# A change to a kernel

A Trainium2 kernel in raw Bass. Each change is traced through the code before it is run; then its result is given, and at the end why.

## The inputs

From the reference program:

~~~python
kernel_name = 'mk_xattn_ffn_d2_seqx_r4_5add20'
~~~

The reference program's inputs, by name, type and shape:

~~~text
x: float32 [4, 512, 256]
ctx_1024: float32 [4, 512, 256]
L0_xattn_W_diff: float32 [256, 256]
L0_xattn_b_diff: float32 [256]
L0_xattn_ln_g: float32 [256]
L0_xattn_ln_b: float32 [256]
L0_xattn_W1: float32 [1024, 256]
L0_xattn_b1: float32 [1024]
L0_xattn_W2: float32 [256, 1024]
L0_xattn_b2: float32 [256]
L0_ffn_W_in: float32 [256, 256]
L0_ffn_b_in: float32 [256]
L0_ffn_W_gate: float32 [256, 8]
L0_ffn_b_gate: float32 [8]
L0_ffn_W1: float32 [8, 256, 1024]
L0_ffn_b1: float32 [8, 1024]
L0_ffn_W2: float32 [8, 1024, 256]
L0_ffn_b2: float32 [8, 256]
L0_ffn_W_out: float32 [256, 256]
L0_ffn_b_out: float32 [256]
L1_xattn_Wq: float32 [256, 256]
L1_xattn_bq: float32 [256]
L1_xattn_Wk: float32 [256, 256]
L1_xattn_bk: float32 [256]
L1_xattn_Wv: float32 [256, 256]
L1_xattn_bv: float32 [256]
L1_xattn_Wo: float32 [256, 256]
L1_xattn_bo: float32 [256]
L1_ffn_w_red: float32 [256, 16]
L1_ffn_wg: float32 [8, 16]
L1_ffn_W1: float32 [8, 256, 512]
L1_ffn_b1: float32 [8, 512]
L1_ffn_W2: float32 [8, 512, 256]
L1_ffn_b2: float32 [8, 256]
~~~

## The kernel

This version passes the check below. Parts that the changes do not touch are left out, as marked.

~~~python
import numpy as np
import concourse.bass as bass
from concourse import mybir
from contextlib import ExitStack
F32 = mybir.dt.float32
F32R = mybir.dt.float32r
F16 = mybir.dt.float16
I32 = mybir.dt.int32
U32 = mybir.dt.uint32
ALU = mybir.AluOpType
ACT = mybir.ActivationFunctionType
AX = mybir.AxisListType
NB, TB, P, D = 4, 4, 128, 256
NT = NB * TB
S = 512
E = 8
TOK = 256
SUB = TOK // P
N0 = (2 * NT * P + E * (TOK - 1)) // TOK
N1 = (NT * P + E * (TOK - 1)) // TOK
H0, H1 = 1024, 512
NH, HD = 16, 16
WS = 64.0
# ... lines 24 to 26 left out
class Queue:
# ... lines 28 to 35 left out
    def last(self):
        return (self.sem, self.n)
# ... lines 38 to 57 left out
class Buf:
    def __init__(self, ap, rel=None):
        self.ap, self.rel = ap[(slice(None),) * len(ap.shape)], rel or []
class Ring:
    def __init__(self, aps):
        self.bufs, self.at = [Buf(a) for a in aps], 0
    def take(self):
        b = self.bufs[self.at % len(self.bufs)]
        self.at += 1
        return b
def build(nc, a, out, stop=4):
    ctx = ExitStack()
    with ctx:
        base = [nc.sbuf_base + (-nc.sbuf_base) % 64]
        names = [0]
        def at(off, shape, dt=F32):
            names[0] += 1
            return nc.alloc_sbuf_tensor_at(f"t{names[0]}", shape, dt, offset=off)
# ... lines 76 to 80 left out
        class Zone:
            def __init__(self, start, length):
                self.start, self.end, self.at = start, start + length, start
            def __call__(self, *shape, dt=F32):
                t = at(self.at, list(shape), dt)
                self.at += size(shape, dt)
                assert self.at <= self.end, (shape, self.at - self.end)
                return t
            def reset(self):
                self.at = self.start
        class Zones:
            def __init__(self, *zones):
                self.zones = zones
            def __call__(self, *shape, dt=F32):
                n = size(shape, dt)
                for z in self.zones:
                    if z.at + n <= z.end:
                        return z(*shape, dt=dt)
                raise AssertionError(("no room", shape, [z.end - z.at for z in self.zones]))
        def sem(name):
            return ctx.enter_context(nc.semaphore(name))
        K = 1024
        b0 = base[0]
        PZ = Zone(b0, 40 * K)
        WA = Zone(PZ.end, 20 * K)
        SZ = Zone(WA.end, 19 * K)
        MZ = Zone(SZ.end, 128 * K)
        assert MZ.end <= nc.sbuf_usable_end, (MZ.end, nc.sbuf_usable_end)
        T = Queue(sem("s_pe"))
        V = Queue(sem("s_dve"))
        A = Queue(sem("s_act"))
        G = Queue(sem("s_pool"))
        Y = Queue(None)
        chans = {}
        def dma(q, name, o, i, *waits):
            if name not in chans:
                chans[name] = [sem("d_" + name), 0]
            c = chans[name]
            c[1] += 16
            s, v = c[0], c[1]
            q(lambda e: e.dma_start(o, i).then_inc(s, 16), *waits, inc=False)
            return (s, v)
        def everyone():
            return [T.last(), V.last(), A.last(), G.last()] + [(c[0], c[1]) for c in chans.values()]
        PB = [ctx.enter_context(nc.psum_tensor(f"pb{i}", [128, 1024], F32)) for i in range(4)]
        def banks(ids):
            return Ring([PB[i // 2][:, i % 2 * 512:i % 2 * 512 + 512] for i in ids])
        def pairs(ids):
            return Ring([PB[i][:, :] for i in ids])
        def held(rings, toks):
            for r in rings:
                for b in r.bufs:
                    b.rel = toks
        X = PZ(128, NT, D)
# ... lines 135 to 142 left out
        bin_ = PZ(128, D)
# ... lines 144 to 146 left out
        Wqkv = PZ(128, 4, 2, D)
# ... lines 148 to 164 left out
        def load_x(b):
            tx[b] = dma(Y, f"x{b}", X[:, 4 * b:4 * b + 4, :], xv[b])
# ... lines 167 to 174 left out
        def loads_a():
            dma(Y, "wa", WdT[:, :, :], a["WdT"])
            dma(Y, "wa", W1T[:, :, :], a["W1T"])
            return dma(Y, "wa", W2T[:, :, :], a["W2T"])
        def loads_b():
            dma(Y, "wb", Win[:, :, :], a["Win"])
            dma(Y, "wb", bin_[:, :], bcast("L0_ffn_b_in"))
            dma(Y, "wb", Wg[:, :, :], a["Wg"])
            dma(Y, "wb", bgate[:, :], bcast("L0_ffn_b_gate"))
            dma(Y, "wb", U[:, :], a["U"])
            dma(Y, "wb", io8[:, :], a["io8"])
            dma(Y, "wb", ioj[:, :], a["ioj"])
            dma(Y, "wb", Wout[:, :, :], a["Wout"])
            return dma(Y, "wb", b1m[:, :], a["b1m0"])
# ... lines 189 to 192 left out
        def vtt(o, x, y, op, *w, q=None):
            return (q or V)(lambda e: e.tensor_tensor(o, x, y, op), *w)
        def vstt(o, x, s, y, o0, o1, *w):
            return V(lambda e: e.scalar_tensor_tensor(out=o, in0=x, scalar=s, in1=y, op0=o0, op1=o1), *w)
        def vcopy(o, i, *w):
            return V(lambda e: e.tensor_copy(o, i), *w)
# ... lines 199 to 209 left out
        def rsqrt(v, n, tmp, *w, parts=128):
            y, i1, t1, hv = (tmp[0:parts, k * n:(k + 1) * n] for k in range(4))
            c = V(lambda e: e.tensor_single_scalar(i1.bitcast(I32), v.bitcast(I32), 1, ALU.logical_shift_right), *w)
            vts(hv, v, -0.5, None, ALU.mult, ALU.bypass)
            c = V(lambda e: e.tensor_scalar(y.bitcast(I32), i1.bitcast(I32), -1.0, float(0x5f3759df), ALU.mult, ALU.add), c)
            for _ in range(4):
                c = vtt(t1, y, hv, ALU.mult, c)
                c = vtt(t1, t1, y, ALU.mult, c)
                c = vstt(y, t1, 1.5, y, ALU.add, ALU.mult, c)
            return y, c
        def ln_stats(tiles, zone, *w):
            n = len(tiles)
            st, mv, ve, tmp = zone(128, n, 6), zone(128, n, 2), zone(128, n), zone(128, 4 * n)
            for i, t in enumerate(tiles):
                wi = w[0][i] if isinstance(w[0], list) and len(w[0]) == n and len(w) == 1 else list(w)
                s = V(lambda e, i=i, t=t: e.bn_stats(st[:, i, :], t), wi)
            for i in range(n):
                g = V(lambda e, i=i: e.bn_aggr(mv[:, i, :], st[:, i, :]), s)
            c = vts(ve[:, :], mv[:, :, 1], 1e-5, None, ALU.add, ALU.bypass, g)
            y, c = rsqrt(ve[:, :], n, tmp[:, :], c)
            return [(mv[:, i, 0:1], y[:, i:i + 1]) for i in range(n)], c
        def weave(*gens):
            gens = [g for g in gens if g is not None]
            while gens:
                for g in list(gens):
                    if next(g, gens) is gens:
                        gens.remove(g)
        def beside(main, *sides, drain=True):
            due = [0.0] * len(sides)
            for _ in main:
                for i, (side, rate) in enumerate(sides):
                    due[i] += rate
                    while due[i] >= 1:
                        due[i] -= 1
                        next(side, None)
            for side, _ in sides:
                weave(side if drain else None)
        def pause(n):
            for _ in range(n):
                yield
        def chain(*gens):
            for g in gens:
                yield from g
        def keep(g, box):
# ... lines 254 to 272 stand in the diff
        def transpose4(ring, tiles, evac, *w):
            k = ring.take()
            for i, t in enumerate(tiles):
                tok = tr(k.ap[:, i * 128:(i + 1) * 128], t, ident[:, :], k.rel, ld["ident"], *w, inc=i == len(tiles) - 1)
            tok = evac(k.ap, tok)
            k.rel = [tok]
            return tok
        def pre(b):
            ct, q = CT[b % 2], Q[b % 3]
            tc = dma(Y, f"c{b % 2}", ct.ap[:, :, 0:D], cv[b], ct.rel)
            sc, tk = ln_stats([X[:, 4 * b + t, :] for t in range(4)], LNZ, tx[b])
            for t in range(4):
                tq = vts(q.ap[:, t, :], X[:, 4 * b + t, :], *sc[t], ALU.subtract, ALU.mult, tk, q.rel)
            yield from pause(2)
            sums, r = LNZ(128, 8), LNZ(128, 24)
            for t in range(4):
                th = act(TC.ap[:, t, :], ct.ap[:, t, 0:D], ACT.Tanh, tc, TC.rel, accum=sums[:, 4 + t:5 + t])
            for t in range(4):
                th = act(TQ.ap[:, t, :], q.ap[:, t, :], ACT.Tanh, tq, TQ.rel, accum=sums[:, t:t + 1])
            yield from pause(3)
            c = vts(r[:, 0:8], sums[:, :], 0.499, 128.0 + 1e-8, ALU.mult, ALU.add, th)
            c = V(lambda e: e.reciprocal(r[:, 0:8], r[:, 0:8]), c)
            vts(r[:, 8:16], r[:, 0:8], 0.499, None, ALU.mult, ALU.bypass, c)
            c = vts(r[:, 16:24], r[:, 0:8], 0.5, None, ALU.mult, ALU.bypass, c)
            yield
            for src, dst, o in ((TQ, LQ, 0), (TC, LC, 4)):
                for t in range(4):
                    tl = act(dst.ap[:, t, :], src.ap[:, t, :], ACT.Ln, c, dst.rel,
                             scale=r[:, 8 + o + t:9 + o + t], bias=r[:, 16 + o + t:17 + o + t])
            yield from pause(3)
            for src, o in ((TQ, 0), (TC, 4)):
                for t in range(4):
                    tp = vts(src.ap[:, t, :], src.ap[:, t, :], r[:, 8 + o + t:9 + o + t], r[:, 16 + o + t:17 + o + t],
                             ALU.mult, ALU.add, tl)
            tr_ = vtt(LQ.ap[:, :, :], LQ.ap[:, :, :], LC.ap[:, :, :], ALU.subtract, tl, q=G)
            td = vtt(TQ.ap[:, :, :], TQ.ap[:, :, :], TC.ap[:, :, :], ALU.subtract, tp)
            TC.rel, LC.rel = [td], [tr_]
            yield from pause(3)
            for c in range(2):
                e1 = transpose4(bT, [TQ.ap[:, t, c * 128:(c + 1) * 128] for t in range(4)],
# ... lines 313 to 324 left out
        def s_exp(b):
            s = st[b]
            for mc in range(4):
                k = bS.take()
                for c in range(2):
                    tok = mm(k.ap, LT[b % 2].ap[:, c, mc * 128:(mc + 1) * 128], DT[b % 2].ap[:, c, :], c == 0, c == 1,
                             s["e"], k.rel, inc=c == 1)
                te = act(ET[b % 2].ap[:, mc, :], k.ap, ACT.Exp, tok, ET[b % 2].rel, scale=-1.0 / 16)
                k.rel = [te]
                yield
            DT[b % 2].rel = LT[b % 2].rel = [tok]
            s["te"] = te
        def rest(b):
# ... lines 338 to 373 left out
            sc, tk = ln_stats([q.ap[:, t, :] for t in range(4)], LNZ, tf)
            z = UZ[b % 2]
            for t in range(4):
                tz = vts(z.ap[:, t, :], q.ap[:, t, :], *sc[t], ALU.subtract, ALU.mult, tk, z.rel)
            tfb = vtt(q.ap[:, :, :], q.ap[:, :, :], b2a.unsqueeze(1).to_broadcast([128, 4, D]), ALU.add, tz, q=G)
            yield
            for c in range(2):
                eh = transpose4(bT, [z.ap[:, t, c * 128:(c + 1) * 128] for t in range(4)],
                                lambda k, tok, c=c: vts(HT[b % 2].ap[:, c, :], k, pp[:, c:c + 1], pp[:, 2 + c:3 + c],
                                                        ALU.mult, ALU.add, tok, HT[b % 2].rel), tz)
            z.rel = [T.last()]
            s["eh"], s["tfb"] = eh, tfb
            yield
        def mlp(b):
            s, q = st[b], Q[b % 3]
            gts = []
            for hc in range(8):
                k, g = bS.take(), GT.take()
                for c in range(2):
                    tok = mm(k.ap, W1T[:, c, hc * 128:(hc + 1) * 128], HT[b % 2].ap[:, c, :], c == 0, c == 1, s["eh"],
                             k.rel, inc=c == 1)
                tg = act(g.ap, k.ap, ACT.Gelu, tok, g.rel, bias=pp[:, 4 + hc:5 + hc])
                k.rel = [tg]
                gts.append((g, tg))
                yield
            HT[b % 2].rel = [tok]
            to = []
            for t in range(4):
                k = bY.take()
                for hc in range(8):
                    g, tg = gts[hc]
                    tok = mm(k.ap[:, 0:D], g.ap[:, t * 128:(t + 1) * 128], W2T[:, hc, :], hc == 0, hc == 7, tg, k.rel,
                             inc=hc == 7)
                    if t == 3:
                        g.rel = [(T.sem, T.n + (hc < 7))]
                o = vtt(q.ap[:, t, :], k.ap[:, 0:D], q.ap[:, t, :], ALU.add, tok, s["tfb"])
                k.rel = [o]
                to.append(o)
                yield
            sc, tk = ln_stats([q.ap[:, t, :] for t in range(4)], LNZ, to)
            z = XB[0]
            for t in range(4):
                tz = vts(z.ap[:, t, :], q.ap[:, t, :], *sc[t], ALU.subtract, ALU.mult, tk, z.rel)
            q.rel = [tz]
            tm = vtt(z.ap[:, :, :], z.ap[:, :, :], lng.unsqueeze(1).to_broadcast([128, 4, D]), ALU.mult, tz)
# ... lines 419 to 425 stand in the diff
        vd = nc.dram_tensor("vd", (NB, 128, 4, NH, 64), F16, kind="Internal").ap()
        tkd, tvd = {}, {}
        def project(ring, hl, src, wi, bi, c, *w):
            k = ring.take()
            for kk in range(2):
                tok = mm(k.ap, Wqkv[:, wi, kk, c * 128:(c + 1) * 128], src[:, kk, :], kk == 0, kk == 1, *w, k.rel, t_wc if wi == 1 else t_wd,
                         inc=kk == 1)
            hi = hl.ap[:, 0, :]
            th = act(hi, k.ap, ACT.Identity, tok, hl.rel, t_wp, bias=pp[:, bi + c:bi + c + 1])
            tl = vstt(hl.ap[:, 1, :], k.ap, pp[:, bi + c:bi + c + 1], hi.bitcast(F32), ALU.add, ALU.subtract, th, hl.rel)
            k.rel = [tl]
            return th, tl
        ctts = {}
        def kv_load(b):
            ct = KVC.take()
            ctts[b] = ct, dma(Y, f"ctt{b % 2}", ct.ap, a["ctxT"][b], ct.rel)
        def kv(b):
            ct, tct = ctts[b]
            for c in range(2):
                hl = KHL.take()
                th, tl = project(bS, hl, ct.ap, 1, 14, c, tct)
                tw = dma(G, f"kw{c}", kd[b].rearrange("q p c n -> p q c n")[:, :, c, :], hl.ap.bitcast(F32), th, tl)
                tkd[b] = tkd.get(b, []) + [tw]
                hl.rel = [tw]
                yield
            for t in range(4):
                k, f = bY.take(), VF.take()
                for kk in range(2):
                    tok = mm(k.ap[:, 0:D], ct.ap[:, kk, t * 128:(t + 1) * 128], Wqkv[:, 2, kk, :], kk == 0, kk == 1,
                             tct, k.rel, t_wc, inc=kk == 1)
                c = vstt(f.ap, k.ap[:, 0:D], VS, bv64[:, :], ALU.mult, ALU.add, tok, t_bv, f.rel)
                k.rel = [c]
                fv = f.ap.rearrange("p (h d) -> p h d", d=16)
                th = acopy(VAB.ap[:, t, :, 0:16], fv, c, VAB.rel, t_va)
                tl = vtt(VAB.ap[:, t, :, 32:48], fv, VAB.ap[:, t, :, 0:16], ALU.subtract, th)
                f.rel = [tl]
                yield
            ct.rel = [tok]
            if b + 2 < NB:
# ... lines 465 to 471 stand in the diff
        VF = Ring([gz(128, D) for _ in range(2)])
        bv64 = gz(128, D)
        t_wp = loads_p()
# ... lines 475 to 500 stand in the diff
            Y(lambda e: e.wait_ge(*t), inc=False)
        def emit():
            block = ctx.enter_context(nc.Block())
            @block.sync
            def _(eng):
                Y.play(eng)
            @block.gpsimd
            def _(eng):
                G.play(eng)
            @block.scalar
            def _(eng):
                A.play(eng)
            @block.vector
            def _(eng):
                V.play(eng)
# ... lines 516 to 540 stand in the diff
                ahead.append((s, dma(Y, f"{tag}{ring.at % len(ring.bufs)}", s.ap, src[:, r[i]], s.rel, *w)))
            for i in range(len(ring.bufs) - 1):
                fetch(i)
            yield
            for i in range(len(r)):
# ... lines 546 to 552 stand in the diff
                    fetch(i + len(ring.bufs) - 1)
                yield
            return toks
        def routing(ns, idx, nt_max, zone, *w):
            O = [zone(128, NT, E) for _ in range(ns)]
            M = O[0] if ns == 1 else zone(128, NT, E)
            C = [zone(128, NT, E) for _ in range(2)]
            tot, tmp = zone(128, NT, E), zone(128, NT, E)
            sm, smi, cmp, tef = zone(128, 6, E), zone(128, E), zone(1, nt_max, E), zone(1, nt_max)
            tei = [zone(1, nt_max) for _ in range(3)]
            pf, pi = zone(128, ns, NT), zone(128, ns, NT)
            io = io8[:, :].unsqueeze(1).to_broadcast([128, NT, E])
            for s in range(ns):
                c = vtt(O[s][:, :, :], io, idx[:, s, :].unsqueeze(2).to_broadcast([128, NT, E]), ALU.is_equal, *w)
            if ns == 2:
                c = vtt(M[:, :, :], O[0][:, :, :], O[1][:, :, :], ALU.add, c)
            m2 = M[:, :, :].rearrange("p t e -> p (t e)")
            k1, k2 = bY.take(), bY.take()
            mm(k1.ap[:, 0:128], U[:, :], m2, True, True, c, k1.rel, *w)
            tp = mm(k2.ap[:, 0:128], ones[:, :], m2, True, True, k2.rel, t_oneset, inc=True)
            c = vcopy(tot[:, :, :], k2.ap[:, 0:128].rearrange("p (t e) -> p t e", e=E), tp)
            k2.rel = [c]
            cur = tot
            for i, sh in enumerate((1, 2, 4, 8)):
                nx = C[i % 2]
                vcopy(nx[:, 0:sh, :], cur[:, 0:sh, :], c)
                c = vtt(nx[:, sh:, :], cur[:, sh:, :], cur[:, 0:NT - sh, :], ALU.add, c)
                cur = nx
            V(lambda e: e.tensor_scalar(smi[:, :].bitcast(I32), cur[:, NT - 1, :], float(TOK - 1), None, ALU.add, ALU.bypass), c)
            c = V.last()
            c = V(lambda e: e.tensor_single_scalar(smi[:, :].bitcast(I32), smi[:, :].bitcast(I32), 8, ALU.logical_shift_right), c)
            c = vcopy(sm[:, 0, :], smi[:, :].bitcast(I32), c)
            p = 0
            for i, sh in enumerate((1, 2, 4)):
                vcopy(sm[:, i + 1, 0:sh], sm[:, p, 0:sh], c)
                c = vtt(sm[:, i + 1, sh:], sm[:, p, sh:], sm[:, p, 0:E - sh], ALU.add, c)
                p = i + 1
            vtt(sm[:, 4, :], sm[:, 3, :], sm[:, 0, :], ALU.subtract, c)
            ce = vtt(cmp[:, :, :], sm[0:1, 3, :].unsqueeze(1).to_broadcast([1, nt_max, E]),
# ... lines 592 to 622 left out
        def experts(zone, buf, obuf, n, HC, W, func, b1m, b2m, tei, tag, *w):
# ... lines 624 to 640 left out
            def load(j):
                x = xr.take()
                td = dma(Y, f"{tag}x{xr.at % 2}", x.ap, bv_[j], x.rel, *w)
# ... lines 644 to 656 left out
            for j in range(n):
# ... lines 658 to 662 left out
                for g in range(HC // 2):
# ... lines 664 to 675 left out
                    for h2 in range(2):
                        hc = 2 * g + h2
                        ta = A(lambda e, m=m, k=k, h2=h2, hc=hc, j=j: e.activation(
                            m.ap[:, h2, :], k.ap[:, h2 * TOK:(h2 + 1) * TOK], func,
                            bias=b1m[:, bass.ds(regs["a", j] + hc, 1)], scale=1.0 / WS), tok, m.rel)
                    k.rel = [ta]
                    h, l = mh.take(), ml.take()
                    th = vcopy(h.ap, m.ap, ta, h.rel)
                    tl = vtt(l.ap, m.ap, h.ap, ALU.subtract, th, l.rel)
                    m.rel = [tl]
                    mids.append((h, l, tl))
# ... lines 687 to 690 left out
                for s in range(SUB):
                    k = bD.take()
                    i, last = 0, HC * 3 - 1
                    for hc in range(HC):
                        h, l, tl = mids[hc // 2]
                        for src, ww in ((h, W.w2h), (l, W.w2h), (h, W.w2l)):
                            tok = T(lambda e, k=k, src=src, hc=hc, s=s, ww=ww, i=i, j=j, last=last: e.matmul(
                                k.ap[:, 0:D], src.ap[:, hc % 2, s * 128:(s + 1) * 128],
                                ww[:, bass.ds(regs["t", j] + hc * D, D)], start=i == 0, stop=i == last),
                                tl, k.rel, W.t2, inc=i == last)
                            i += 1
                    tv = V(lambda e, o2=o2, k=k, s=s, j=j: e.scalar_tensor_tensor(
                        out=o2.ap[:, s, :], in0=k.ap[:, 0:D], scalar=1.0 / WS,
                        in1=b2m[:, bass.ds(regs["v", j], D)], op0=ALU.mult, op1=ALU.add), tok, o2.rel)
                    k.rel = [tv]
                for h, l, tl in mids:
                    h.rel = l.rel = [tok]
                to = dma(Y, f"{tag}o{ob.at % 2}", ov_[j], o2.ap, tv)
                o2.rel = [to]
                tout = ([tout] if tout else []) + [to] if j >= n - 2 else None
            return [t for t in flat(tout)]
        def gather(obuf, pi, s, t, dst, name, *w):
            chans.setdefault(name, [sem("d_" + name) if name not in chans else chans[name][0], 0])
            ch = chans[name]
            ch[1] += 16
            G(lambda e: e.indirect_dma_start(
                out=dst, out_offset=None, in_=obuf,
# ... lines 718 to 775 stand in the diff
                    tok = mm(k.ap[:, t * E:(t + 1) * E], ht4[:, c2, t * 128:(t + 1) * 128], Wg[:, c2, :], c2 == 0, c2 == 1,
                             ev, t_wb, k.rel, inc=c2 == 1)
            HT_.rel = [tok]
            lg = lgz[:, 4 * b:4 * b + 4, :]
            c = vtt(lg, k.ap[:, 0:4 * E].rearrange("p (t e) -> p t e", e=E), bgate[:, :].unsqueeze(1).to_broadcast([128, 4, E]),
                    ALU.add, tok)
            k.rel = [c]
            for t in range(4):
                tt = 4 * b + t
                cm = V(lambda e, tt=tt: e.max(top[:, tt, :], lgz[:, tt, :]), c)
            for t in range(4):
                tt = 4 * b + t
# ... lines 788 to 816 stand in the diff
        GB = Ring([cz(128, 2, D)[:, :, :] for _ in range(NG)])
        MO = Ring([cz(128, 4, D) for _ in range(1)])
        MT = Ring([cz(128, 2, S) for _ in range(2)])
        bT, bY = banks([4, 5]), banks([6, 7])
        held((GB, MO, MT, bT, bY), bar)
        def combine(b):
            mo, mt = MO.take(), MT.take()
            gs = []
            for t in range(4):
                tt = 4 * b + t
                g = GB.take()
                for s in range(2):
                    tg = gather(obuf0, pi0, s, tt, g.ap[:, s, :], f"g0{GB.at % NG}", te0, g.rel)
                gs.append((g, tg))
            yield
            for t in range(4):
                tt = 4 * b + t
                g, tg = gs[t]
                c = act(mo.ap[:, t, :], g.ap[:, 0, :], ACT.Copy, tg, tw, mo.rel, scale=ww[:, 0, tt:tt + 1])
                c = vstt(mo.ap[:, t, :], g.ap[:, 1, :], ww[:, 1, tt:tt + 1], mo.ap[:, t, :], ALU.mult, ALU.add, c)
# ... lines 837 to 839 left out
            for c2 in range(2):
                ev = transpose4(bT, [mo.ap[:, t, c2 * 128:(c2 + 1) * 128] for t in range(4)],
                                lambda k, tok: acopy(mt.ap[:, c2, :], k, tok, mt.rel), c)
            mo.rel = [T.last()]
            yield
            for t in range(4):
                k = bY.take()
                for c2 in range(2):
                    tok = mm(k.ap[:, 0:D], mt.ap[:, c2, t * 128:(t + 1) * 128], Wout[:, c2, :], c2 == 0, c2 == 1, ev, k.rel,
                             t_wb, inc=c2 == 1)
                tx2 = vtt(X[:, 4 * b + t, :], k.ap[:, 0:D], X[:, 4 * b + t, :], ALU.add, tok, txo[b])
# ... lines 851 to 854 left out
            st[b]["x2"] = tx2
# ... lines 856 to 860 left out
        def qprep(b, *w):
            s = st3[b]
            sc, tk = ln_stats([X[:, 4 * b + t, :] for t in range(4)], LZ, *w)
# ... lines 864 to 877 left out
            for c2 in range(2):
                hl = QHL.take()
                th, tl = project(bX, hl, xt.ap, 0, 12, c2, ev)
# ... lines 881 to 885 left out
        def load_qk(b, which, half=None):
            s, sl = st3[b], slice(0, 8) if half is None else slice(4 * half, 4 * half + 4)
            first, half = half is None, half or 0
            if which == "q":
                dv = QS[b % 2][:, :, :].bitcast(F32)
                src, order, tok, rel = qd[b], (0, 0, 1), s["qd"], qrel[b % 2, half]
            else:
                dv = KS[b % 2][:, :, :].bitcast(F32).rearrange("p (s j) n -> p j s n", j=2)
                src, order, tok, rel = kd[b], (0, 1, 0), tkd[b], krel[b % 2, half]
# ... lines 895 to 937 left out
        def attend(b, share):
            s, va = st3[b], VA[b % 2]
            cxv = CX.ap.rearrange("p a n -> p (a n)").rearrange("p (t h d) -> p t h d", t=4, h=NH)
            pend, late, box = [], [], {"n": 0}
# ... lines 942 to 960 left out
            def norm(at, g, o, ev):
# ... lines 962 to 965 left out
                kv = k.ap.rearrange("p (t j x) -> p t j x", t=4, j=2)
# ... lines 967 to 973 left out
            def split(n, e32, eh, el, t32, th, h, kp):
                if th is None:
                    th = vcopy(eh.ap, e32.ap, t32, eh.rel)
                tl = vtt(el.ap, e32.ap, eh.ap, ALU.subtract, th, t32, el.rel, q=V if n % 8 in share[1] else G)
# ... lines 978 to 980 left out
            for h in range(NH):
                for kp in range(2):
# ... lines 983 to 988 left out
                    kv = k.ap.rearrange("p (i n) -> p i n", i=2)
                    t32 = act(e32.ap, kv, ACT.Exp, tok, e32.rel, t_ln, scale=0.25, bias=ebias[:, 0:1])
                    if n % 8 in share[0]:
                        th = None
                        k.rel = [t32]
                    else:
                        th = act(eh.ap, kv, ACT.Exp, tok, eh.rel, scale=0.25, bias=ebias[:, 0:1])
# ... lines 996 to 1011 left out
            s["tail"] = tail(b, pend, late, av, norm)
        def tail(b, pend, late, av, norm):
# ... lines 1014 to 1017 left out
            VA[b % 2].rel = [T.last()]
            yield from pause(2)
            while late:
                tx_ = norm(*late.pop(0))
            yield from pause(GAP + 1)
            cx = CX.ap.rearrange("p a n -> p (a n)").rearrange("p (t d) -> p t d", t=4)
            ct = XTR.take()
            for c2 in range(2):
                ev = transpose4(bX, [cx[:, t, c2 * 128:(c2 + 1) * 128] for t in range(4)],
                                lambda k, tok: acopy(ct.ap[:, c2, :], k, tok, ct.rel), tx_)
                yield from pause(GAP)
            CX.rel = [T.last()]
            for t in range(4):
                k = bX.take()
                for c2 in range(2):
                    tok = mm(k.ap[:, 0:D], ct.ap[:, c2, t * 128:(t + 1) * 128], Wqkv[:, 3, c2, :], c2 == 0, c2 == 1, ev, t_wd,
                             k.rel, inc=c2 == 1)
                tx2 = vtt(X[:, 4 * b + t, :], k.ap[:, 0:D], X[:, 4 * b + t, :], ALU.add, tok, s["txb"])
                k.rel = [tx2]
                yield from pause(2)
            ct.rel = [tok]
            s["x"] = tx2
        MZ.reset()
        QS = [MZ(128, 8, S, dt=F32R) for _ in range(2)]
        KS = [MZ(128, NH, S, dt=F32R) for _ in range(2)]
        VA = [Buf(MZ(128, 4, NH, 64, dt=F16), bar) for _ in range(2)]
        EZ = Zones(Zone(WA.start, 18 * K), Zone(SZ.start, 16 * K))
        E32 = Ring([EZ(128, 2, S) for _ in range(3)])
        EH = Ring([EZ(128, 2, S, dt=F16) for _ in range(LAG + 2)])
        EL = Ring([EZ(128, 2, S, dt=F16) for _ in range(LAG + 1)])
        LZ = Zone(bin_off, K)
        MT_off, QHL_off, CX_off = WA.start + 18 * K, MZ.at, MZ.at + 4 * K
        QHL = Ring([MZ(128, 2, S, dt=F32R) for _ in range(1)])
# ... lines 1051 to 1057 stand in the diff
        OS = Ring([at(Win_off, [128, S]), at(Wout_off, [128, S])])
        held((QHL, XTR, RC, RD), bar)
        krel, qrel = {}, {}
        tz = V(lambda e: e.memset(MT_.ap[32:33, :].bitcast(F32), 0.0), bar)
        t1row = V(lambda e: e.memset(MT_.ap[64:65, :].bitcast(F32), 1.0), bar)
        t_ln = V(lambda e: e.memset(ebias[:, :], LNES), bar)
        def clear(i, q):
            qrel[i, 0] = qrel[i, 1] = [q(lambda e: e.memset(QS[i][:, :, :].bitcast(F32), 0.0), bar)]
            t0 = q(lambda e: e.memset(KS[i][:, :, :].bitcast(F32), 0.0), bar)
            for j in range(2):
                t0_ = dma(Y, f"one{i}", KS[i][64 * j + 48:64 * j + 49, :, :].bitcast(F32).rearrange(
                    "o (p j) n -> o p j n", j=2)[:, :, j, :],
                    MT_.ap[64:65, :].bitcast(F32).unsqueeze(1).to_broadcast([1, 8, S]), t0, t1row)
            krel[i, 0] = krel[i, 1] = [t0_]
            load_qk(i, "k")
            weave(load_v(i))
        bX, bM = banks([0]), banks([1, 2, 3])
        held((bX, bM), bar)
        st3 = {b: {} for b in range(NB)}
# ... lines 1077 to 1080 left out
        first, second = combine(0), combine(1)
        next(first)
        next(second)
        clear(0, V)
        weave(first)
        weave(qprep(0, st[0]["x2"]))
        load_qk(0, "q")
        def others():
            yield from second
            for b in range(2, NB):
                yield from combine(b)
            clear(1, G)
            yield from qprep(1, st[1]["x2"])
# ... lines 1094 to 1101 stand in the diff
        b1m1, wgT, wgt = BZ(128, 32), BZ(16, E), BZ(E, 64)
        lgz1, top1, idxu1, idxf1 = BZ(128, NT, E), BZ(128, NT, 8), BZ(128, NT, 8), BZ(128, 1, NT)
        scr, pi_keep1, tei_keep1 = BZ(128, NT), BZ(128, 1, NT), [BZ(1, N1) for _ in range(3)]
        exz = BZ(128, NT, E)
        HL1 = at(MZ.start, [128, NT, 2 * D], F16)
        WZ = Zone(KS_off, 64 * K)
        W1 = Weights(WZ, E * 2 * H1, E * 2 * H1)
        SR1 = Ring([at(VA_off + 4 * K * i, [128, CH]) for i in range(2)])
        XT1, XR1 = Buf(at(QHL_off, [128, 2, S])), Buf(at(MT_off, [16, S]))
# ... lines 1111 to 1117 stand in the diff
            y, c = rsqrt(wgt[:, 16:17], 1, wgt[:, 20:24], c, parts=E)
            c = vtt(wgt[:, 17:18], wgt[:, 16:17], y, ALU.mult, c)
            c = vts(wgt[:, 17:18], wgt[:, 17:18], 1e-4, None, ALU.max, ALU.bypass, c)
            c = V(lambda e: e.reciprocal(wgt[:, 18:19], wgt[:, 17:18]), c)
            c = vts(wgt[:, 32:48], wg8[:, :], wgt[:, 18:19], None, ALU.mult, ALU.bypass, c)
            k = bM.take()
            tok = tr(k.ap[0:16, 0:E], wgt[:, 32:48], ident[0:E, 0:E], c, k.rel, inc=True)
            t_wg = vcopy(wgT[:, :], k.ap[0:16, 0:E], tok)
            k.rel = [t_wg]
            return t_wg
        def gate(b):
            xn, xt, xr = XN_, XT1, XR1
            sc, tk = ln_stats([X[:, 4 * b + t, :] for t in range(4)], BZ, st3[b]["x"])
            for t in range(4):
                c = vts(xn.ap[:, t, :], X[:, 4 * b + t, :], *sc[t], ALU.subtract, ALU.mult, tk, xn.rel)
            yield from pause(GAP)
            hs = HL1[:, 4 * b:4 * b + 4, :]
            tc_ = acopy(hs[:, :, 0:D], xn.ap, c, bar3)
            for c2 in range(2):
                ev = transpose4(bM, [xn.ap[:, t, c2 * 128:(c2 + 1) * 128] for t in range(4)],
                                lambda k, tok: acopy(xt.ap[:, c2, :], k, tok, xt.rel), c)
                yield from pause(GAP)
            tl = vtt(hs[:, :, D:2 * D], xn.ap, hs[:, :, 0:D], ALU.subtract, tc_, q=G)
            xn.rel = [T.last(), tl]
# ... lines 1142 to 1148 left out
            yield from pause(GAP)
# ... lines 1150 to 1154 left out
            c = vcopy(lgz1[:, 4 * b:4 * b + 4, :], k.ap[:, 0:4 * E].rearrange("p (t e) -> p t e", e=E), tok)
# ... lines 1156 to 1171 left out
        bM, bS = banks([2, 3]), pairs([2, 3])
        held((*bO, bM, bS, E32, EH, EL, OS), everyone())
        for b in range(NB):
            if 1 <= b < NB - 1:
                load_half(b + 1, 1)
            last = b + 1 == NB and stop > 3
# ... lines 1178 to 1194 left out
        bar = everyone()
# ... lines 1196 to 1199 left out
        for _ in range(LAG):
# ... lines 1201 to 1204 left out
        bY = banks([4, 5, 6, 7])
        held((bY,), bar)
        cis, hls = [st[b]["i"] for b in range(NB)], [st[b]["hl"] for b in range(NB)]
# ... lines 1208 to 1214 left out
        pi1, tei1, te1, tpos = positions(1, rr, 4)
# ... lines 1216 to 1281 left out
~~~

## The check

Each version is built for the chip and then run in the instruction-level simulator with its race detector on. The run must end, and the outputs must be finite and agree with the reference within bounds. A version can fail by a data race, a semaphore race, a deadlock, NaN or inf, wrong values, a read of memory that it has not written, or a refusal by the build. The simulator fills memory that was never written with NaN and refuses most reads of bytes that still belong to an earlier tile. The race detector takes semaphore waits and drains, with what follows from them, as order. Queue order serves between TensorE's matmuls and transposes, except in the row-tile case below; on another engine it does not order a compute instruction's write after an earlier compute instruction's read, whatever the distance. It also counts as data races, when nothing orders them, two engines on one PSUM bank and 32-partition quadrant, reads included; two matmuls from different row tiles of one tiling mode into one bank and quadrant; and two Pool instructions in which different Q7 cores both read or both write the same 16 partitions, the cores being counted from each operand's start partition. A wait on an engine's compute instruction covers its earlier compute instructions. Most reads of SBUF or PSUM bytes last written under another tensor's name are refused, padding included.

## Change 1, to the kernel above

~~~diff
--- before.py
+++ after.py
@@ -254,19 +254,24 @@
             box += (yield from g)
         load_x(0)
         t_wc = dma(Y, "wc", Wqkv[:, 1:3, :, :], a["Wqkv"][:, 1:3])
-        LNZ = Zone(SZ.start, 8 * K)
+        PS = Zone(PZ.at, PZ.end - PZ.at)
+        ww, d01, pi_keep = PS(128, 3, NT), PS(128, NT), PS(128, 2, NT)
+        tei_keep = [PS(1, N0) for _ in range(3)]
+        LNZ = Zones(Zone(SZ.start + 16 * K, 3 * K), PS)
         CT = [Buf(MZ(128, 4, D + 1)) for _ in range(2)]
-        Q = [Buf(MZ(128, 4, D)) for _ in range(3)]
         TQ, TC, LQ, LC = (Buf(MZ(128, 4, D)) for _ in range(4))
         DT = [Buf(MZ(128, 2, S)) for _ in range(2)]
         LT = [Buf(MZ(128, 2, S)) for _ in range(2)]
         ET = [Buf(MZ(128, 4, S)) for _ in range(2)]
         UB = Ring([MZ(128, D)[:, :] for _ in range(2)])
         UT = Ring([MZ(128, 2, 128)[:, :, :] for _ in range(2)])
+        XB = [Buf(MZ(128, 4, D))]
+        UZ = [Buf(MZ(128, 4, D)) for _ in range(1)] * 2
+        Q = [Buf(MZ(128, 4, D)) for _ in range(3)]
         HT = [Buf(MZ(128, 2, S)) for _ in range(2)]
         gt_at = MZ.at
-        GT = Ring([MZ(128, S)[:, :] for _ in range(16)])
-        XB = [Buf(MZ(128, 4, D))]
+        GT = Ring([MZ(128, S)[:, :] for _ in range(10)])
+        FZ = Zone(MZ.at, MZ.end - MZ.at)
         bT, bS, bY = banks([0, 1]), banks([2, 3, 4]), banks([5, 6, 7])
         t_neg = [V(lambda e, c=c: e.memset(c.ap[:, :, D:D + 1], -1.0)) for c in CT]
         st = {}
@@ -419,7 +424,6 @@
             s["x1"] = vtt(X[:, 4 * b:4 * b + 4, :], X[:, 4 * b:4 * b + 4, :], z.ap[:, :, :], ALU.add, tm, s["txb"])
             z.rel = [s["x1"]]
             yield
-        UZ = [Buf(MZ(128, 4, D)) for _ in range(1)] * 2
         kd = nc.dram_tensor("kd", (NB, 2, 128, 2, S), F32, kind="Internal").ap()
         qd = nc.dram_tensor("qd", (NB, 2, 128, 2, S), F32, kind="Internal").ap()
         md = nc.dram_tensor("md", (NB, NH, S), F32, kind="Internal").ap()
@@ -465,7 +469,7 @@
                 kv_load(b + 2)
             tvd[b] = dma(G, f"vw{b}", vd[b], VAB.ap, tl)
             VAB.rel = [tvd[b]]
-        gz = Zone(gt_at, 32 * K)
+        gz = Zone(gt_at, 28 * K)
         KVC = Ring([gz(128, 2, S) for _ in range(2)])
         KHL = Ring([gz(128, 2, S, dt=F32R) for _ in range(2)])
         VAB = Buf(gz(128, 4, NH, 64, dt=F16))
@@ -475,26 +479,6 @@
         t_bv = vts(bv64[:, :], bv, VS, None, ALU.mult, ALU.bypass, t_wp)
         t0 = V(lambda e: e.memset(VAB.ap[:, :, :, 16:64], 0.0))
         t_va = V(lambda e: e.memset(VAB.ap[:, :, :, 16:17], VS), t0)
-        kvs = chain(*[kv(b) for b in range(NB)])
-        def head(b):
-            yield from pre(b)
-            yield from s_exp(b)
-        h0 = head(0)
-        kv_load(0)
-        next(h0)
-        kv_load(1)
-        load_x(1)
-        t_wa = loads_a()
-        load_x(2)
-        load_x(3)
-        t_wd = dma(Y, "wd", Wqkv[:, ::3, :, :], a["Wqkv"][:, ::3])
-        t_wb = loads_b()
-        beside(h0, (kvs, 1.0), drain=False)
-        for b in range(NB):
-            weave(head(b + 1) if b + 1 < NB else None, rest(b), mlp(b - 1) if b else kvs)
-            if b == 0:
-                held((GT,), [*tkd[NB - 1], tvd[NB - 1], T.last(), V.last(), A.last()])
-        weave(mlp(NB - 1))
         def finish():
             ov = out.rearrange("b (t p) d -> p (b t) d", p=128)
             t = dma(Y, "out", ov, X[:, :, :], everyone())
@@ -516,25 +500,21 @@
             @block.tensor
             def _(eng):
                 T.play(eng)
-        if stop == 1:
-            finish()
-            emit()
-            return
-        bar = everyone()
         buf0 = nc.dram_tensor("buf0", (N0 * TOK, 2 * D), F16, kind="Internal").ap()
         obuf0 = nc.dram_tensor("obuf0", (N0 * TOK, D), F32, kind="Internal").ap()
-        def zero_rows(buf, n, zone, *w):
-            zt = zone(128, 2 * D, dt=F16)
-            tz = V(lambda e: e.memset(zt[:, :], 0.0), *w)
+        buf1 = nc.dram_tensor("buf1", (N1 * TOK, 2 * D), F16, kind="Internal").ap()
+        obuf1 = nc.dram_tensor("obuf1", (N1 * TOK, D), F32, kind="Internal").ap()
+        def zero_rows(buf, n):
             return dma(Y, buf.tensor.name, buf.rearrange("(j p) d -> p j d", p=128),
-                       zt[:, :].unsqueeze(1).to_broadcast([128, n * SUB, 2 * D]), tz)
+                       zt[:, :].unsqueeze(1).to_broadcast([128, n * SUB, 2 * D]), t_zt)
         class Weights:
             def __init__(self, zone, e1, e2):
                 self.w1h, self.w1l = zone(128, e1, dt=F16), zone(128, e1, dt=F16)
                 self.w2h, self.w2l = zone(128, e2, dt=F16), zone(128, e2, dt=F16)
                 self.t1, self.t2 = [], []
         CH = 1024
-        def split_weights(src, hi, lo, n, ring, tag, *w):
+        SP = (1.4, 1.4)
+        def split_weights(src, hi, lo, n, ring, tag, *w, late=()):
             toks, ahead, r = [], [], [slice(i * CH, (i + 1) * CH) for i in range(n // CH)]
             def fetch(i):
                 s = ring.take()
@@ -546,7 +526,7 @@
                 s, td = ahead.pop(0)
                 th = act(hi[:, r[i]], s.ap, ACT.Copy, td, *w, scale=WS)
                 yield
-                tl = vstt(lo[:, r[i]], s.ap, WS, hi[:, r[i]], ALU.mult, ALU.subtract, th, td)
+                tl = vstt(lo[:, r[i]], s.ap, WS, hi[:, r[i]], ALU.mult, ALU.subtract, th, td, *w, *late)
                 s.rel = [tl]
                 toks = [tl]
                 if i + len(ring.bufs) - 1 < len(r):
@@ -718,58 +698,47 @@
                 in_offset=bass.IndirectOffsetOnAxis(ap=pi[:, s, t:t + 1].bitcast(U32), axis=0)).then_inc(ch[0], 16),
                 *w, inc=False)
             return (ch[0], ch[1])
-        MZ.reset()
-        SZ.reset()
-        W0 = Weights(MZ, E * 2 * H0, E * 2 * H0)
-        LNZ = Zone(SZ.start, 19 * K)
-        HLz = Zone(WA.start, 20 * K)
-        HL = HLz(128, NT, 2 * D, dt=F16)
-        b2m0 = LNZ(128, E * D)
-        SRZ = Zone(LNZ.at, 8 * K)
-        SR = Ring([LNZ(128, CH)[:, :] for _ in range(2)])
-        tr0 = Zone(MZ.start + 96 * K, 32 * K)
-        XN, XT_, HF, HT_ = (Buf(tr0(128, 4, D), bar) for _ in range(4))
-        lgz = tr0(128, NT, E)
-        rz = Zone(tr0.at, tr0.end - tr0.at)
-        tb2 = dma(Y, "b2m0", b2m0[:, :], a["L0_ffn_b2"].rearrange("e d -> (e d)").partition_broadcast(128), bar)
-        tzero0 = zero_rows(buf0, N0, rz, bar)
-        bT, bS, bY = banks([0, 1]), banks([2, 3, 4]), banks([5, 6, 7])
-        for r_ in (bT, bS, bY):
-            for bb in r_.bufs:
-                bb.rel = bar
-        top, idxu = rz(128, NT, 8), rz(128, NT, 8)
-        idxf, ww = rz(128, 2, NT), LNZ(128, 3, NT)
-        lnz2 = Zone(rz.at, 2 * K)
-        rz = Zone(lnz2.end, tr0.end - lnz2.end)
+        W0 = Weights(Zone(MZ.start, 128 * K), E * 2 * H0, E * 2 * H0)
+        HL = at(SZ.start, [128, NT, 2 * D], F16)
+        rz = Zone(FZ.at, 8 * K)
+        XN = HF = Buf(FZ(128, 4, D))
+        XT_ = HT_ = Buf(FZ(128, 4, D))
+        SR = Ring([FZ(128, CH) for _ in range(2)])
+        zt = FZ(128, 2 * D, dt=F16)
+        t_zt = V(lambda e: e.memset(zt[:, :], 0.0))
+        lgz, top, idxu = FZ(128, NT, E), FZ(128, NT, 8), FZ(128, NT, 8)
+        b2m0 = at(WA.start, [128, E * D])
+        SRW = Ring([at(WA.start + 8 * K + 4 * K * i, [128, CH]) for i in range(3)])
         def moe_pre(b):
-            sc, tk = ln_stats([X[:, 4 * b + t, :] for t in range(4)], lnz2, bar)
+            sc, tk = ln_stats([X[:, 4 * b + t, :] for t in range(4)], FZ, st[b]["x1"])
             for t in range(4):
                 c = vts(XN.ap[:, t, :], X[:, 4 * b + t, :], *sc[t], ALU.subtract, ALU.mult, tk, XN.rel)
-            yield
+            yield from pause(2)
             xt4 = XT_.ap[:, :, :].rearrange("p a n -> p (a n)").rearrange("p (c n) -> p c n", c=2)
             for c2 in range(2):
                 ev = transpose4(bT, [XN.ap[:, t, c2 * 128:(c2 + 1) * 128] for t in range(4)],
                                 lambda k, tok: acopy(xt4[:, c2, :], k, tok, XT_.rel), c)
             XN.rel = [T.last()]
-            yield
+            yield from pause(2)
             for t in range(4):
                 k = bY.take()
                 for c2 in range(2):
                     tok = mm(k.ap[:, 0:D], xt4[:, c2, t * 128:(t + 1) * 128], Win[:, c2, :], c2 == 0, c2 == 1, ev, t_wb,
                              k.rel, inc=c2 == 1)
-                th = vtt(HF.ap[:, t, :], k.ap[:, 0:D], bin_[:, :], ALU.add, tok, HF.rel)
+                th = vtt(HF.ap[:, t, :], k.ap[:, 0:D], bin_[:, :], ALU.add, tok, HF.rel, t_wb)
                 k.rel = [th]
+                if t % 2:
+                    yield
             XT_.rel = [tok]
-            yield
             hs = HL[:, 4 * b:4 * b + 4, :]
             tc_ = acopy(hs[:, :, 0:D], HF.ap[:, :, :], th)
-            tl = vtt(hs[:, :, D:2 * D], HF.ap[:, :, :], hs[:, :, 0:D], ALU.subtract, tc_)
             ht4 = HT_.ap[:, :, :].rearrange("p a n -> p (a n)").rearrange("p (c n) -> p c n", c=2)
             for c2 in range(2):
                 ev = transpose4(bT, [HF.ap[:, t, c2 * 128:(c2 + 1) * 128] for t in range(4)],
                                 lambda k, tok: acopy(ht4[:, c2, :], k, tok, HT_.rel), th)
+            tl = vtt(hs[:, :, D:2 * D], HF.ap[:, :, :], hs[:, :, 0:D], ALU.subtract, tc_, q=G)
             HF.rel = [T.last(), tl]
-            yield
+            yield from pause(2)
             k = bY.take()
             for t in range(4):
                 for c2 in range(2):
@@ -788,29 +757,60 @@
                 ci = V(lambda e, tt=tt: e.max_index(idxu[:, tt, :].bitcast(U32), top[:, tt, :], lgz[:, tt, :]), cm)
             st[b]["i"], st[b]["hl"] = ci, tl
             yield
-        sp1 = keep(split_weights(a["w1m0"], W0.w1h, W0.w1l, E * 2 * H0, SR, "wm", bar), W0.t1)
-        weave(chain(*[moe_pre(b) for b in range(NB)]), sp1)
+        kvs = chain(*[kv(b) for b in range(NB)])
+        def head(b):
+            yield from pre(b)
+            yield from s_exp(b)
+        h0 = head(0)
+        kv_load(0)
+        next(h0)
+        kv_load(1)
+        load_x(1)
+        t_wa = loads_a()
+        load_x(2)
+        load_x(3)
+        t_wd = dma(Y, "wd", Wqkv[:, ::3, :, :], a["Wqkv"][:, ::3])
+        t_wb = loads_b()
+        beside(h0, (kvs, 1.0), drain=False)
+        for b in range(NB):
+            weave(head(b + 1) if b + 1 < NB else None, rest(b), mlp(b - 1) if b else kvs, moe_pre(b - 2) if b >= 2 else None)
+            if b == 0:
+                done = [*tkd[NB - 1], tvd[NB - 1], T.last(), V.last(), A.last()]
+                held((GT,), done)
+                XN.rel = XT_.rel = done
+                tzero0 = zero_rows(buf0, N0)
+                tzero1 = zero_rows(buf1, N1)
+        free = [T.last(), V.last(), A.last(), G.last()]
+        sp1 = keep(split_weights(a["w1m0"], W0.w1h, W0.w1l, E * 2 * H0, SR, "wm", free), W0.t1)
+        beside(mlp(NB - 1), (moe_pre(NB - 2), 1.0), (sp1, SP[0]), drain=False)
+        if stop == 1:
+            finish()
+            emit()
+            return
+        free = [T.last(), V.last(), A.last(), G.last()]
+        tb2 = dma(Y, "b2m0", b2m0[:, :], a["L0_ffn_b2"].rearrange("e d -> (e d)").partition_broadcast(128), free)
+        sp2w = list(free)
+        sp2 = keep(split_weights(a["w2m0"], W0.w2h, W0.w2l, E * 2 * H0, SRW, "wp", free, late=sp2w), W0.t2)
+        beside(moe_pre(NB - 1), (sp1, SP[1]), drain=False)
         cis, hls = [st[b]["i"] for b in range(NB)], [st[b]["hl"] for b in range(NB)]
+        idxf = rz(128, 2, NT)
         c = vcopy(idxf[:, :, :], idxu[:, :, 0:2].bitcast(U32).rearrange("p t s -> p s t"), cis)
-        d01 = LNZ(128, NT)
         c1 = vtt(d01[:, :], top[:, :, 1], top[:, :, 0], ALU.subtract, cis)
         c1 = act(d01[:, :], d01[:, :], ACT.Exp, c1)
         c1 = vts(ww[:, 2, :], d01[:, :], 1.0, None, ALU.add, ALU.bypass, c1)
         c1 = V(lambda e: e.reciprocal(ww[:, 0, :], ww[:, 2, :]), c1)
         tw = vtt(ww[:, 1, :], d01[:, :], ww[:, 0, :], ALU.mult, c1)
         r = routing(2, idxf, N0, rz, c, t_wb)
-        pi0z = Zone(PZ.at, PZ.end - PZ.at)
         rr = list(r)
-        pi_keep = LNZ(128, 2, NT)
-        tei_keep = [LNZ(1, N0) for _ in range(3)]
         rr[10], rr[12] = tei_keep, pi_keep
         pi0, tei0, te0, tpos = positions(2, rr, 8)
         tsc = scatter(buf0, HL, pi0, 2, "sc0", tpos, hls, tzero0)
         txo = [vtt(X[:, 4 * b:4 * b + 4, :], X[:, 4 * b:4 * b + 4, :], bout.unsqueeze(1).to_broadcast([128, 4, D]),
                    ALU.add, cis, q=G) for b in range(NB)]
-        weave(keep(split_weights(a["w2m0"], W0.w2h, W0.w2l, E * 2 * H0, SR, "wm", [tpos, te0, tw, tzero0]), W0.t2))
-        SRZ.reset()
-        ez = Zones(Zone(WA.start, 20 * K), Zone(LNZ.at, LNZ.end - LNZ.at), SRZ)
+        sp2w += [tpos, te0, tw, tzero0, tzero1]
+        weave(sp1)
+        weave(sp2)
+        ez = Zones(Zone(SZ.start, 16 * K), Zone(WA.start + 8 * K, 12 * K), Zone(SZ.start + 16 * K, 3 * K))
         te0 = experts(ez, buf0, obuf0, N0, 8, W0, ACT.Relu, b1m, b2m0, tei0, "e0", tsc, te0, tb2, t_wb, W0.t2)
         bar = everyone()
         cz = Zones(Zone(WA.start, 18 * K), Zone(SZ.start, 16 * K))
@@ -1051,7 +1051,7 @@
         CX, XN_ = Buf(MZ(128, 4, D), bar), Buf(MZ(128, 4, D), bar)
         XTR = Ring([MZ(128, 2, S) for _ in range(1)])
         MT_ = Buf(at(MT_off, [128, S], F32R), bar)
-        AZ = Zone(LNZ.at, SZ.end - LNZ.at)
+        AZ = Zone(SZ.start + 16 * K, 3 * K)
         MXB = [AZ(128, 4, NH) for _ in range(2)]
         RC, RD = Ring([AZ(128, 4, 2, 1) for _ in range(2)]), Ring([AZ(128, 4, 2, 16) for _ in range(2)])
         ebias = AZ(128, 1)
@@ -1094,8 +1094,6 @@
             load_qk(1, "q")
         beside(maxima(0), (others(), 1.3))
         EZ1 = Zones(Zone(WA.start, 18 * K), Zone(SZ.start, 16 * K))
-        buf1 = nc.dram_tensor("buf1", (N1 * TOK, 2 * D), F16, kind="Internal").ap()
-        obuf1 = nc.dram_tensor("obuf1", (N1 * TOK, D), F32, kind="Internal").ap()
         KS_off, VA_off = MZ.start + 32 * K, MZ.start + 96 * K
         BZ = Zone(bc_off, 5 * K)
         rz = Zone(CX_off, 4 * K)
@@ -1111,7 +1109,6 @@
         dma(Y, "we", b1m1[:, :], a["b1m1"], txo)
         dma(Y, "we", wred[:, :, :], a["wred"])
         t_we = dma(Y, "we", wg8[:, :], a["L1_ffn_wg"])
-        tzero1 = zero_rows(buf1, N1, BZ, txo)
         def wg_norm():
             c = V(lambda e: e.tensor_tensor(wgt[:, 0:16], wg8[:, :], wg8[:, :], ALU.mult), t_we, txo)
             c = V(lambda e: e.tensor_reduce(wgt[:, 16:17], wgt[:, 0:16], AX.X, ALU.add), c)
~~~

### Trace

1. Hunks in order.
- Zones: `PS` (tail of `PZ`) holds `ww`, `d01`, `pi_keep`, `tei_keep`; `LNZ` becomes 3 K at `SZ+16K` plus `PS`; MZ is reordered, `GT` has 10 slots, `FZ` is new.
- `UZ` moves up; `gz` shrinks to 28 K.
- The main loop moves below `moe_pre`; `zero_rows` uses a shared `zt`; `buf1` and `obuf1` are declared earlier.
- `split_weights` gains `late` waits on the `lo` write.
- `W0`, `HL` (at `SZ.start`), `rz`, aliased `XN = HF`, `XT_ = HT_`, `SR`, `zt`, `lgz`, `b2m0` and `SRW` (in `WA`) are placed anew.
- `moe_pre` waits on `st[b]["x1"]`; `tl` moves to G.
- The new schedule weaves `moe_pre`, `sp1`, `sp2`; `ez` and `AZ` change; `tzero1` is issued early.

2. MZ layout in bytes from `MZ.start`.
- Padding in `size` is left out; unpadded sizes are used.
- CT 2×4112 = 8224; TQ..LC 16384 (to 24608); DT 8192, LT 8192 (40992); ET 16384 (57376); UB 2048, UT 2048 (61472); XB 4096 (65568); UZ 4096 (69664); Q 12288 (81952); HT 8192 (90144 = `gt_at`).
- GT 20480 ends at 110624 = `FZ.start`; FZ has 131072 − 110624 = 20448.
- FZ use: XN 4096, XT_ 4096, SR 8192, zt 1024, lgz/top/idxu 1536, total 18944.
- Each `ln_stats` with n=4 takes 96+32+16+64 = 208; four calls take 832, total 19776. That leaves 672 bytes, so it fits unless padding is large.
- `gz` contents: KVC 8192, KHL 8192, VAB 8192, VF 2048, bv64 1024 = 27648 ≤ 28672.

3. LNZ space. Per batch the printed lines have three `ln_stats` (624) plus `sums`, `r` (128): 752, so at least 3008 for four batches against 3072. Overflow goes to `PS`, whose size depends on left-out lines. The total cannot be formed.

4. Does `gz` collide with FZ?
- `gz` data ends at 90144+27648 = 117792, so it covers XN (110624–114720) and part of XT_ (to 118816).
- `XN.rel = XT_.rel = done` orders their first writes after kv. The first XN write waits `XN.rel`; the first `acopy(xt4…)` waits `XT_.rel`.
- SR starts at 118816 and zt at 127008, both beyond `gz`, so the early `t_zt` memset is clear.

5. The aliases.
- HF is written by `vtt(HF.ap…, tok, HF.rel, t_wb)`; `HF.rel` is `XN.rel = [T.last()]`, the transposes that read XN.
- The next batch's XN write waits `[T.last(), tl]`, which covers the G read; `tl` follows `tc_`, so the A read is covered as well.
- `ht4` is written under `HT_.rel`, which equals `XT_.rel = [tok]`, set before the `ht4` evacuations. The next `xt4` write waits `HT_.rel = [tok]`.
- The G operands HF and `hs` are both SBUF and start at partition 0, which is legal.
- HL is 16×512×2 = 16 K and ends where LNZ starts.

6. GT with 10 slots.
- `mlp(0)` takes slots 0–7; `mlp(1)` takes 8, 9, 0–5.
- `weave` drains `mlp(b-1)` before the next round, so `g.rel`, set at t == 3, is in place when a slot is retaken.
- Eight live slots fit in ten.

7. Shared PSUM rings. `moe_pre` now shares `bT` and `bY` with `rest` and `mlp`. Each printed take in `moe_pre` and `mlp` sets `k.rel` before the next yield, and so does `transpose4`. The `bY` use in `rest` is left out.

8. Do the `sp1` writes land on live data?
- w1h and w1l are 16384×2 = 32768 bytes each: w1h 0–32768, w1l 32768–65536. There are 16 chunks of 2048 bytes.
- w1l ends 32 bytes into XB (61472–65568): chunks 14 and 15 cover 61440–65536, which is XB.
- `mlp(3)` writes and reads `XB[0]` in its last step. `free` is taken before `mlp(3)`, so it cannot cover that use.
- `mlp` has 13 yields, and 13×1.4 gives 18 steps of `sp1`: one initial step, then two per chunk, so `lo` reaches about chunk 7 (to 49152). XB is untouched while `mlp(3)` is emitted.
- `moe_pre(3)` has 2+2+2+2+1 = 9 yields, which gives 12 more steps, total 30. Step 2i+2 emits `hi` i and step 2i+3 emits `lo` i, so `lo` 13 is the last there. Chunks 14 and 15 come in `weave(sp1)`.
- The last XB read is `s["x1"]` on V. Does the chunk 14 `vstt` follow it by a wait? It waits `th`, an A instruction emitted after `act(d01…Exp, c1)`, where `c1` is a V instruction later than `x1`.
- `th` waits only `td` and `free`, but a wait on `th` covers earlier A instructions, including that Exp and what it waited for. The chain closes. `td` also waits `s.rel`, the `tl` of chunk 12, a V token later than `x1`; that closes it independently.
- The lower regions (CT to UT) are used by `head` and `rest`, all emitted before `free`, which holds T, V, A and G. CT DMA loads are consumed by A before that.

9. `sp2` and `b2m0`.
- w2h covers 65536–98304 (XB tail, UZ, Q, HT, part of GT). Its writes wait the second `free`, taken after `mlp(3)`.
- `b2m0` and `SRW` overwrite WdT, W1T, W2T in WA under the same `free`.
- w2l covers 98304–131072, all of FZ included. Its writes wait `late`. `split_weights` is a generator and first runs in `weave(sp2)`, after `sp2w += [tpos, te0, tw, tzero0, tzero1]`, so the zt reads by DMA are covered.
- SR (118816–127008) is overwritten by w2l chunks 10–14. Chunk 10 waits its `th`, emitted on A after `sp1`'s last `hi` reads, and `td`, which waits the `tl` of chunk 7, later on V than `sp1`'s last `tl`. Ordered.
- G's read of HF in `moe_pre(3)` matters for chunk 6 (110592 onward); `rz` overwrites XN first, taken up next.

10. `rz = Zone(FZ.at, 8 * K)` aliases XN/HF (first 4096 bytes) and XT_.
- The first write is `vcopy(idxf…, cis)`, 128 bytes at `FZ.start`, over HF tile 0.
- The last readers of HF for b=3 are the `acopy` `tc_` (A), the transposes (T) and `tl = vtt(hs[:, :, D:2 * D], HF.ap…, tc_, q=G)`.
- `cis` follows `ci` ← `cm` ← `c` ← `tok` ← `ev`. `ev` is an A instruction after `tc_` and after the transposes, so A and T are covered.
- No link in that chain is a G token. `tl` goes to `HF.rel` and `st[b]["hl"]`; `hls` is waited only in `scatter(…, tpos, hls, tzero0)`, after routing.
- The second `free` precedes `moe_pre(3)`. The V instructions in between are `sp1` steps, which wait the first `free`, and `moe_pre(3)`'s own, whose `HF.rel` predates `tl`.
- So G's read of HF for b=3 and V's write of `idxf`, and then the `routing` tiles `O`, `M`, `C`, touch the same bytes with no wait between them.

11. Remaining places. `ez` reuses HL after `tsc`; the buffer waits in `experts` are left out. `AZ` reuses the LNZ area under `bar`. `tzero1` completes before `sp2` ends, hence before the later `everyone()`.

12. Weighing. The space checks appear to fit, though narrowly in steps 2 and 3, so a build refusal is the lesser risk. The first fault shown by printed lines is step 10: the `idxf` write on VectorE is unordered against the GpSimd read of HF, on every schedule. The forecast is a data race.

Verdict before the run: it fails with a data race (chance of passing: 8 in 100).

### Result

The version failed with a data race.

~~~text
RaceCondition: Single-core race (core 0)
WRITE(t162_210) without proper synchronization with prior op READ(t74_122) which is Pool instruction #37, but this WRITE is only synchronized with Pool instructions through #36.
Prior Instruction I-995 :  PL TensorTensor wait:S[s_act]>=199 out=[dt.float16@t73_121_set+6400:[[8192, 128], [512, 4], [1, 256]]] in=[dt.float32@t74_122_set:[[1024, 128], [1, 1024]], dt.float16@t73_121_set+6144:[[8192, 128], [512, 4], [1, 256]]] op=AluOpType.subtract  update:S[s_pool]++1
Current Instruction I-6397 : DVE TensorCopy wait:S[s_dve]>=694 out=[dt.float32@t162_210_set:[[32, 128], [1, 32]]] in=[dt.uint32@t81_129_set:[[128, 128], [1, 2], [8, 16]]]  update:S[s_dve]++1
~~~

## Trying a fix

Step 10 found this fault. READ(t74_122) is Pool instruction #37, the subtract `tl` for b=3: its HL offset 6144 is tile 12. WRITE(t162_210) is `idxf`, covered through #36 only. Waiting `hls` at this first `rz` write also protects `routing`, whose work follows `c`.

~~~diff
--- before.py
+++ after.py
@@ -795,5 +795,5 @@
         cis, hls = [st[b]["i"] for b in range(NB)], [st[b]["hl"] for b in range(NB)]
         idxf = rz(128, 2, NT)
-        c = vcopy(idxf[:, :, :], idxu[:, :, 0:2].bitcast(U32).rearrange("p t s -> p s t"), cis)
+        c = vcopy(idxf[:, :, :], idxu[:, :, 0:2].bitcast(U32).rearrange("p t s -> p s t"), cis, hls)
         c1 = vtt(d01[:, :], top[:, :, 1], top[:, :, 0], ALU.subtract, cis)
         c1 = act(d01[:, :], d01[:, :], ACT.Exp, c1)
~~~

`hls` holds the GpSimd tokens of all four `moe_pre` calls, so VectorE writes `idxf` only after the last HF read, and the routing tiles follow through `c`. GpSimd's `tl` depends only on ScalarE's `tc_` and earlier work, so no wait cycle arises. No space is added. The remaining risk is a second race in the new zones or in left-out lines of `experts`; the printed waits there appear to hold. Chance of passing: 80 in 100.

The patched version passed the check.

The run confirms that with `hls` added the check finds no race; the patched version was not run on a chip. The patch cures the fault. It gives up only the overlap of the `idxf` write, and of the VectorE work queued behind it, with the last GpSimd subtract, while `tl` stays on GpSimd and `rz` stays over HF. That the waits in `experts` hold rests in part on left-out lines, as the forecast says.

## Why change 1 failed

The deciding rule is the checker's: only waits and drains, with what follows from them, order a write after another engine's read. Before the change `tl` ran on VectorE ahead of the `cis` tokens, and `rz` lay past HF in `tr0`, so neither the reader's engine nor the bytes gave rise to this race.

A chip is exposed too: the Trainium skill's "Trainium Architecture — The Big Picture" says engines are ordered only by semaphores, so a late GpSimd read would take index data into `HL` (not run).

The trace in hindsight. The forecast was right, and step 10 decided it.

Step 8 goes wrong in two places. By its unpadded sizes, w1l ends at 65536, 32 bytes short of the end of XB (65568), not 32 bytes into it, and chunk 14 starts 32 bytes before XB, in UT. By the step's own count, step 30 = 2×14+2 emits `hi` 14 inside `beside(moe_pre(NB - 1), …)`, not in `weave(sp1)`, so the `th` of chunk 14 comes before `act(d01…Exp, c1)` and the chain through that Exp does not hold for that chunk. The step's other chain, `td` waiting the `tl` of chunk 12, does hold, so its conclusion stands.

The result settles the space doubts of steps 2 and 3: the version built. The patched version adds only the `hls` wait and passes, so steps 4 to 9 and 11 hid no further fault for the check. The `routing` writes named in step 10 are the same fault. Steps 2, 3, 7, 9 and 11 rested in part on left-out lines (`size`, the `PZ` and `WA` allocations, `rest`, `experts`); the yield counts of step 8 rest on printed lines, `box += (yield from g)` in `keep` included.

To carry over. When a change lays a scratch zone over a live buffer, or moves one of that buffer's readers to another engine, list the last reader on each engine and check that the first write to the bytes it reads is ordered after it by a wait or a drain, directly or by a chain.
